# Two multi-query attention layers with residuals, pipelined over batches

A Trainium2 kernel in raw Bass, and a series of changes to it. Each change is traced through the code, then its result is given.

Each batch passes through two attention layers, and the pair of a layer and a batch is a unit; `run_units` interleaves them as A(0), A(1), B(0), A(2), B(1) and so on, with a `Fori` loop between static first and last bodies. Every engine runs its own stream of stages: the tensor engine projects, transposes and multiplies into eight PSUM banks (`Q` has three, `SP` two, `O` two, `Y` one), the scalar engine does copies, squares, logarithms and exponentials, the vector engine does statistics and softmax arithmetic, Pool adds masks and divides, and the sync engine moves data. Projections split each fp32 operand into a high and a low float32r part and add three products. Order comes from semaphores that count units or batches: `done` is a unit's number plus one, `prev` is its number, and `sdone` is its batch plus one.

## The inputs

The reference program's inputs, by name, type and shape:

~~~text
x: float32 [64, 128, 512]
fside_16xSxS_0: float32 [16, 128, 128]
cond_64: float32 [64, 64]
mask_BxS_bk0: bool [64, 128]
mask_BxS_bf1: bool [64, 128]
L0_cond_g_in: float32 [512]
L0_cond_null_attn_bias: float32 [16]
L0_cond_Wq: float32 [512, 1024]
L0_cond_Wkv: float32 [512, 128]
L0_cond_Wo: float32 [1024, 512]
L0_cond_g_out: float32 [512]
L1_cond_g_norm: float32 [512]
L1_cond_Wq: float32 [512, 1024]
L1_cond_Wkv: float32 [512, 128]
L1_cond_q_scale: float32 [64]
L1_cond_k_scale: float32 [64]
L1_cond_null_attn_bias: float32 [16]
L1_cond_w0: float32 [1, 512]
L1_cond_b0: float32 [512]
L1_cond_g0: float32 [512]
L1_cond_w1: float32 [512, 512]
L1_cond_b1: float32 [512]
L1_cond_g1: float32 [512]
L1_cond_w2: float32 [512, 16]
L1_cond_b2: float32 [16]
L1_cond_Wout: float32 [1024, 512]
L1_cond_g_out: float32 [512]
~~~

## The kernel

This version passes the check below.

~~~python
from contextlib import ExitStack
import concourse.bass as bass
from concourse import mybir
F32 = mybir.dt.float32
F32R = mybir.dt.float32r
U8 = mybir.dt.uint8
ALU = mybir.AluOpType
ACT = mybir.ActivationFunctionType
AX = mybir.AxisListType
P = 128
EPS = 1e-5
NEG = -1e38
NORM_FLOOR = 1e-24
NORM_SCALE = 2.0 ** 16
LN_NORM_ROOT = 8 * 0.6931471805599453
class Unit:
    def __init__(self, layer, batch, done, prev, same, sdone):
        self.layer, self.batch, self.done, self.prev, self.same, self.sdone = layer, batch, done, prev, same, sdone
def static_unit(layer, batch, nb):
    if layer == 0:
        u = 0 if batch == 0 else 2 * batch - 1
    else:
        u = 2 * batch + 2 if batch < nb - 1 else 2 * nb - 1
    return Unit(layer, batch, u + 1, u, batch, batch + 1)
def wait(eng, sem, value):
    if isinstance(value, int) and value <= 0:
        return
    eng.wait_ge(sem, value)
def wait_apart(eng, sem, value, passed):
    if not isinstance(value, int):
        eng.wait_ge(sem, value)
        eng.sem_inc(passed, 1)
    else:
        wait(eng, sem, value)
def run_units(eng, body, nb):
    A = lambda a: static_unit(0, a, nb)
    B = lambda b: static_unit(1, b, nb)
    body(A(0), None, None, None, True)
    body(A(1), A(0), None, B(0), True)
    with eng.Fori(2, nb - 1) as i:
        v = {0: i}
        for k in range(-3, 2):
            v[10 + k] = eng.snap(i * 2 + k)
        im1 = eng.snap(i - 1)
        im2 = eng.snap(i - 2)
        ip1 = eng.snap(i + 1)
        a = Unit(0, i, v[10], v[9], i, ip1)
        ap = Unit(0, im1, v[8], v[7], im1, i)
        bo = Unit(1, im2, v[9], v[8], im2, im1)
        bn = Unit(1, im1, v[11], v[10], im1, i)
        body(a, ap, bo, bn, True)
    body(A(nb - 1), A(nb - 2), B(nb - 3), B(nb - 2), False)
    body(None, A(nb - 1), B(nb - 2), B(nb - 1), False)
    body(None, None, B(nb - 1), None, False)
def build(nc, x, bias0, null_kv, keep0, keep1, L0, L1, out):
    NB, S, D = x.shape
    H = bias0.shape[0]
    INNER = L0["Wq"].shape[1]
    DH = INNER // H
    KC = D // P
    PAIRS = H // 2
    COLS = INNER + 2 * DH + H
    HG = 6
    QB = [(0, HG * DH), (HG * DH, 2 * HG * DH), (2 * HG * DH, COLS)]
    QH = [(0, HG), (HG, 2 * HG), (2 * HG, H)]
    Q2 = 2 * HG * DH
    KO, VO, SO = INNER - Q2, INNER - Q2 + DH, INNER - Q2 + 2 * DH
    CH = 4
    NCH = H // CH
    assert S == P and DH == 64 and COLS - Q2 <= 512 and D == 512
    ctx = ExitStack()
    with ctx:
        def sb(name, shape, dt=F32, where=ctx):
            return where.enter_context(nc.sbuf_tensor(name, shape, dt))
        def sem(name):
            return ctx.enter_context(nc.semaphore(name))
        psum = ctx.enter_context(nc.psum_tensor("psum", [P, 8, 512], F32))
        Q = [psum[:, b, :] for b in range(3)]
        SP = [psum[:, 3 + b, :] for b in range(2)]
        O = [psum[:, 5 + b, :] for b in range(2)]
        Y = psum[:, 7, :]
        w_hi = [sb(f"w_hi{n}", [P, KC, COLS], F32R) for n in range(2)]
        w_lo = [sb(f"w_lo{n}", [P, KC, COLS], F32R) for n in range(2)]
        wo_hi = [sb(f"wo_hi{n}", [P, PAIRS, D], F32R) for n in range(2)]
        wo_lo = [sb(f"wo_lo{n}", [P, PAIRS, D], F32R) for n in range(2)]
        bias = [sb(f"bias{n}", [P, H, S]) for n in range(2)]
        g_out = [sb(f"g_out{n}", [P, D]) for n in range(2)]
        null_bias = [sb(f"null_bias{n}", [P, H]) for n in range(2)]
        k_scale = [sb(f"k_scale{n}", [P, 1]) for n in range(2)]
        null_v = sb("null_v", [P, DH])
        null_v_col = sb("null_v_col", [P, 1])
        ident = sb("ident", [P, P])
        eps_col = sb("eps_col", [P, 1])
        root_col = sb("root_col", [P, 1])
        k_diag = sb("k_diag", [P, 2 * S])
        setup(nc, ctx, null_kv, bias0, L0, L1, dict(
            KC=KC, COLS=COLS, INNER=INNER, DH=DH, H=H, D=D, S=S, PAIRS=PAIRS, w_hi=w_hi, w_lo=w_lo, wo_hi=wo_hi, wo_lo=wo_lo,
            bias=bias, g_out=g_out, null_bias=null_bias, k_scale=k_scale, null_v=null_v, null_v_col=null_v_col, ident=ident,
            eps_col=eps_col, root_col=root_col, k_diag=k_diag, psum=psum))
        xa = sb("xa", [P, D])
        x_res = sb("x_res", [P, D])
        x1 = sb("x1", [P, D])
        x1_res = sb("x1_res", [P, D])
        x_out = sb("x_out", [P, D])
        xn = sb("xn", [P, D])
        x_hi = sb("x_hi", [P, D], F32R)
        x_lo = sb("x_lo", [P, D], F32R)
        q_sb = sb("q_sb", [P, INNER])
        q_t = sb("q_t", [P, INNER])
        k_dup = sb("k_dup", [P, 2, DH])
        v_diff = [sb(f"v_diff{n}", [P, DH]) for n in range(2)]
        s0 = [sb(f"s0_{n}", [P, H]) for n in range(2)]
        masked_bias = sb("masked_bias", [P, H, S])
        pad_neg = sb("pad_neg", [P, S])
        keep = [sb(f"keep{n}", [P, S], U8) for n in range(2)]
        probs = sb("probs", [P, H, S + 1])
        o_hi = sb("o_hi", [P, PAIRS * P], F32R)
        o_lo = sb("o_lo", [P, PAIRS * P], F32R)
        bn_in = sb("bn_in", [P, 6])
        mv_in = sb("mv_in", [P, 2])
        rstd_in = sb("rstd_in", [P, 1])
        ln_in = sb("ln_in", [P, 1])
        bn_out = sb("bn_out", [P, 6])
        mv_out = sb("mv_out", [P, 2])
        rstd_out = sb("rstd_out", [P, 1])
        ln_out = sb("ln_out", [P, 1])
        norm_sq = sb("norm_sq", [P, H + 1])
        norm_ln = sb("norm_ln", [P, H + 1])
        norm_inv = sb("norm_inv", [P, H + 1])
        neg_max = sb("neg_max", [P, H])
        den = sb("den", [P, H])
        den_inv = sb("den_inv", [P, H])
        xa_loaded, x_res_loaded = sem("xa_loaded"), sem("x_res_loaded")
        keep_loaded = [sem(f"keep_loaded{n}") for n in range(2)]
        x1_copied, out_stored = sem("x1_copied"), sem("out_stored")
        bn_in_done, mv_in_done, ln_in_done, rstd_in_done = (sem(n) for n in ("bn_in_done", "mv_in_done", "ln_in_done", "rstd_in_done"))
        xn_done, xt_done, x_hi_done, x_lo_done = (sem(n) for n in ("xn_done", "xt_done", "x_hi_done", "x_lo_done"))
        proj_done = [sem(f"proj_done{n}") for n in range(3)]
        q_ready = [sem(f"q_ready{n}") for n in range(3)]
        q_squared = [sem(f"q_squared{n}") for n in range(3)]
        norm_summed = [sem(f"norm_summed{n}") for n in range(3)]
        norm_floored = [sem(f"norm_floored{n}") for n in range(3)]
        norm_ln_done = [sem(f"norm_ln_done{n}") for n in range(3)]
        norm_inv_done = [sem(f"norm_inv_done{n}") for n in range(3)]
        k_ready, s0_scaled, s0_done = sem("k_ready"), sem("s0_scaled"), sem("s0_done")
        kt_done, k_diag_done = sem("kt_done"), sem("k_diag_done")
        qt_done = [sem(f"qt_done{n}") for n in range(2)]
        qt_copied = [sem(f"qt_copied{n}") for n in range(2)]
        pad_neg_done, masked_bias_done = sem("pad_neg_done"), sem("masked_bias_done")
        scores_done = [sem(f"scores_done{n}") for n in range(NCH)]
        s0_placed = sem("s0_placed")
        biased = [sem(f"biased{n}") for n in range(NCH)]
        max_done = [sem(f"max_done{n}") for n in range(NCH)]
        exp_done = [sem(f"exp_done{n}") for n in range(NCH)]
        den_inv_done = [sem(f"den_inv_done{n}") for n in range(NCH)]
        probs_done = [sem(f"probs_done{n}") for n in range(NCH)]
        pt_done = [sem(f"pt_done{n}") for n in range(NCH)]
        pt_copied = [sem(f"pt_copied{n}") for n in range(NCH)]
        values_done = [sem(f"values_done{n}") for n in range(2)]
        o_hi_done = [sem(f"o_hi_done{n}") for n in range(2)]
        o_lo_done = [sem(f"o_lo_done{n}") for n in range(2)]
        y_done, bn_out_done, mv_out_done, ln_out_done, rstd_out_done, y_read = (
            sem(n) for n in ("y_done", "bn_out_done", "mv_out_done", "ln_out_done", "rstd_out_done", "y_read"))
        layer_done = [sem(f"layer_done{n}") for n in range(2)]
        sp_passed, dve_passed, pool_passed = sem("sp_passed"), sem("dve_passed"), sem("pool_passed")
        block = ctx.enter_context(nc.Block())
        @block.sync
        def _(sp):
            def load_xa(batch):
                sp.dma_start(xa[:, :], x[batch]).then_inc(xa_loaded, 16)
            def load_keep(layer, batch):
                src = (keep0, keep1)[layer][batch]
                sp.dma_start(keep[layer][:, :], src.unsqueeze(0).to_broadcast([P, S])).then_inc(keep_loaded[layer], 16)
            load_xa(0)
            load_keep(0, 0)
            load_keep(1, 0)
            def body(a, a_prev, b_old, b_new, more):
                if a and more:
                    wait_apart(sp, xn_done, a.done, sp_passed)
                    load_xa(a.batch + 1)
                if a_prev:
                    wait_apart(sp, layer_done[0], a_prev.sdone, sp_passed)
                if a:
                    sp.dma_start(x_res[:, :], x[a.batch]).then_inc(x_res_loaded, 16)
                if a and more:
                    wait_apart(sp, pad_neg_done, a.done, sp_passed)
                    load_keep(0, a.batch + 1)
                if b_old:
                    wait_apart(sp, layer_done[1], b_old.sdone, sp_passed)
                    sp.dma_start(out[b_old.batch], x_out[:, :]).then_inc(out_stored, 16)
                if b_new:
                    sp.dma_start(x1_res[:, :], x1[:, :]).then_inc(x1_copied, 16)
                    if not (isinstance(b_new.batch, int) and b_new.batch == NB - 1):
                        wait_apart(sp, pad_neg_done, b_new.done, sp_passed)
                        load_keep(1, b_new.batch + 1)
            run_units(sp, body, NB)
            sp.wait_ge(out_stored, 16 * NB)
        @block.tensor
        def _(pe):
            def transpose_x(u):
                wait(pe, xn_done, u.done)
                wait(pe, k_diag_done, u.prev)
                for c in range(KC):
                    t = nc.tensor.transpose(Q[2][:, c * P:(c + 1) * P], xn[:, c * P:(c + 1) * P], ident[:, :])
                t.then_inc(xt_done, 1)
            def project(u):
                wait(pe, x_lo_done, u.done)
                for b in (2, 0, 1):
                    if b < 2:
                        wait(pe, qt_copied[b], u.prev)
                    lo, hi = QB[b]
                    n = 0
                    for xs, ws in ((x_hi, w_hi), (x_lo, w_hi), (x_hi, w_lo)):
                        for c in range(KC):
                            m = nc.tensor.matmul(Q[b][:, 0:hi - lo], xs[:, c * P:(c + 1) * P], ws[u.layer][:, c, lo:hi],
                                                 start=(n == 0), stop=(n == 3 * KC - 1))
                            n += 1
                    m.then_inc(proj_done[b], 1)
            def transpose_q(u):
                wait(pe, k_ready, u.done)
                wait(pe, q_ready[2], u.done)
                nc.tensor.transpose(Q[2][:, 0:P], k_dup[:, :, :].rearrange("p a d -> p (a d)"), ident[:, :]).then_inc(kt_done, 1)
                wait(pe, q_ready[0], u.done)
                wait(pe, q_ready[1], u.done)
                for j in range(PAIRS):
                    t = nc.tensor.transpose(Q[j // 4][:, (j % 4) * P:(j % 4 + 1) * P], q_sb[:, j * P:(j + 1) * P], ident[:, :])
                    if j % 4 == 3:
                        t.then_inc(qt_done[j // 4], 1)
            def scores(u):
                wait(pe, k_diag_done, u.done)
                wait(pe, qt_copied[0], u.done)
                wait(pe, qt_copied[1], u.done)
                for c in range(NCH):
                    if c < 2:
                        wait(pe, pt_copied[c + 2], u.prev)
                    else:
                        wait(pe, biased[c - 2], u.done)
                    for jj in range(2):
                        j = 2 * c + jj
                        m = nc.tensor.matmul(SP[c % 2][:, jj * 2 * S:(jj + 1) * 2 * S], q_t[:, j * P:(j + 1) * P], k_diag[:, :],
                                             start=True, stop=True)
                    m.then_inc(scores_done[c], 1)
            def transpose_p(u):
                for c in range(NCH):
                    wait(pe, probs_done[c], u.done)
                    wait(pe, biased[c + 2] if c < 2 else pt_copied[c - 2], u.done)
                    for h in range(CH):
                        t = nc.tensor.transpose(SP[c % 2][:, h * S:(h + 1) * S], probs[:, c * CH + h, 0:S], ident[:, :])
                    t.then_inc(pt_done[c], 1)
            def values(u):
                for g in range(2):
                    wait(pe, pt_copied[2 * g], u.done)
                    wait(pe, pt_copied[2 * g + 1], u.done)
                    wait(pe, o_lo_done[g], u.prev)
                    for par in range(2):
                        m = nc.tensor.matmul(O[g][par * DH:(par + 1) * DH, :], v_diff[u.layer][:, :],
                                             probs[:, 8 * g + par:8 * g + 8:2, 0:S], start=True, stop=True)
                    m.then_inc(values_done[g], 1)
            def project_out(u):
                wait(pe, y_read, u.prev)
                n = 0
                for g in range(2):
                    wait(pe, o_lo_done[g], u.done)
                    for os, ws in ((o_hi, wo_hi), (o_lo, wo_hi), (o_hi, wo_lo)):
                        for j in range(4 * g, 4 * g + 4):
                            m = nc.tensor.matmul(Y[:, 0:D], os[:, j * P:(j + 1) * P], ws[u.layer][:, j, :],
                                                 start=(n == 0), stop=(n == 3 * PAIRS - 1))
                            n += 1
                m.then_inc(y_done, 1)
            def body(a, a_prev, b_old, b_new, more):
                for stage, u in ((transpose_x, a), (scores, b_old), (project, a), (transpose_p, b_old), (transpose_q, a),
                                 (values, b_old), (scores, a), (project_out, b_old), (transpose_x, b_new), (transpose_p, a),
                                 (project, b_new), (values, a), (transpose_q, b_new), (project_out, a)):
                    if u:
                        stage(u)
            run_units(pe, body, NB)
        @block.scalar
        def _(act):
            def root(var, tmp, res, ready, between, finished, u):
                wait(act, ready, u.done)
                nc.scalar.activation(tmp, var, ACT.Ln, bias=eps_col[:, 0:1]).then_inc(between, 1)
                wait(act, between, u.done)
                nc.scalar.activation(res, tmp, ACT.Exp, scale=-0.5).then_inc(finished, 1)
            def rstd_of_input(u):
                root(mv_in[:, 1:2], ln_in[:, :], rstd_in[:, :], mv_in_done, ln_in_done, rstd_in_done, u)
            def rstd_of_output(u):
                root(mv_out[:, 1:2], ln_out[:, :], rstd_out[:, :], mv_out_done, ln_out_done, rstd_out_done, u)
            def split_x(u):
                wait(act, xt_done, u.done)
                nc.scalar.copy(x_hi[:, :], Q[2][:, :]).then_inc(x_hi_done, 1)
            def take_q(u):
                if u.layer == 0:
                    for b in (0, 1):
                        lo, hi = QH[b]
                        wait(act, proj_done[b], u.done)
                        nc.scalar.copy(q_sb[:, lo * DH:hi * DH], Q[b][:, 0:(hi - lo) * DH]).then_inc(q_ready[b], 1)
                    return
                def square(b):
                    lo, hi = QH[b]
                    wait(act, proj_done[b], u.done)
                    if b == 2:
                        nc.scalar.activation(k_dup[:, 0, :], Q[2][:, KO:KO + DH], ACT.Square,
                                             accum_out=norm_sq[:, H:H + 1])
                    nc.scalar.activation(q_sb[:, lo * DH:hi * DH], Q[b][:, 0:(hi - lo) * DH],
                                         ACT.Square).then_inc(q_squared[b], 1)
                def inverse_root(b):
                    lo, hi = QH[b]
                    hi += (b == 2)
                    wait(act, norm_floored[b], u.sdone)
                    nc.scalar.activation(norm_ln[:, lo:hi], norm_sq[:, lo:hi], ACT.Ln,
                                         scale=NORM_SCALE).then_inc(norm_ln_done[b], 1)
                    wait(act, norm_ln_done[b], u.sdone)
                    nc.scalar.activation(norm_inv[:, lo:hi], norm_ln[:, lo:hi], ACT.Exp, scale=-0.5,
                                         bias=root_col[:, 0:1]).then_inc(norm_inv_done[b], 1)
                square(2)
                square(0)
                inverse_root(2)
                square(1)
                inverse_root(0)
                inverse_root(1)
            def take_qt(u):
                for g in range(2):
                    wait(act, qt_done[g], u.done)
                    nc.scalar.copy(q_t[:, g * 512:(g + 1) * 512], Q[g][:, :]).then_inc(qt_copied[g], 1)
            def exponential(u):
                for c in range(NCH):
                    wait(act, max_done[c], u.done)
                    for h in range(c * CH, (c + 1) * CH):
                        e = nc.scalar.activation(probs[:, h, :], probs[:, h, :], ACT.Exp, bias=neg_max[:, h:h + 1],
                                                 accum_out=den[:, h:h + 1])
                    e.then_inc(exp_done[c], 1)
            def take_pt(u):
                for c in range(NCH):
                    wait(act, pt_done[c], u.done)
                    nc.scalar.copy(probs[:, c * CH:(c + 1) * CH, 0:S],
                                   SP[c % 2].rearrange("p (h s) -> p h s", h=CH)).then_inc(pt_copied[c], 1)
            def split_o(u):
                for g in range(2):
                    wait(act, values_done[g], u.done)
                    nc.scalar.activation(o_hi[:, g * 512:(g + 1) * 512], O[g], ACT.Identity,
                                         bias=null_v_col[:, 0:1]).then_inc(o_hi_done[g], 1)
            def body(a, a_prev, b_old, b_new, more):
                for stage, u in ((rstd_of_input, a), (split_x, a), (exponential, b_old), (rstd_of_output, a_prev), (take_q, a),
                                 (take_pt, b_old), (take_qt, a), (split_o, b_old), (rstd_of_input, b_new), (exponential, a),
                                 (split_x, b_new), (rstd_of_output, b_old), (take_pt, a), (take_q, b_new), (split_o, a),
                                 (take_qt, b_new)):
                    if u:
                        stage(u)
            run_units(act, body, NB)
        @block.vector
        def _(dve):
            def normalise(u):
                if u.layer == 0:
                    wait(dve, xa_loaded, u.sdone * 16)
                    src = xa
                else:
                    wait(dve, layer_done[0], u.sdone)
                    src = x1
                nc.vector.bn_stats(bn_in[:, :], src[:, :]).then_inc(bn_in_done, 1)
                wait_apart(dve, bn_in_done, u.done, dve_passed)
                nc.vector.bn_aggr(mv_in[:, :], bn_in[:, :]).then_inc(mv_in_done, 1)
                wait(dve, rstd_in_done, u.done)
                wait(dve, xt_done, u.prev)
                nc.vector.tensor_scalar(xn[:, :], src[:, :], mv_in[:, 0:1], rstd_in[:, 0:1], ALU.subtract,
                                        ALU.mult).then_inc(xn_done, 1)
            def split_x(u):
                wait(dve, x_hi_done, u.done)
                nc.vector.tensor_tensor(x_lo[:, :], Q[2][:, :], x_hi[:, :].bitcast(F32), ALU.subtract).then_inc(x_lo_done, 1)
            def take_kv(u):
                kv = Q[2]
                if u.layer == 0:
                    wait(dve, proj_done[2], u.done)
                else:
                    wait(dve, q_squared[2], u.sdone)
                nc.vector.tensor_tensor(v_diff[u.layer][:, :], kv[:, VO:VO + DH], null_v[:, :], ALU.subtract)
                if u.layer == 0:
                    nc.vector.tensor_tensor(s0[0][:, :], kv[:, SO:SO + H], null_bias[0][:, :], ALU.add)
                    nc.vector.tensor_copy(k_dup[:, :, :], kv[:, KO:KO + DH].unsqueeze(1).to_broadcast([P, 2, DH])).then_inc(k_ready, 1)
                    nc.vector.tensor_copy(q_sb[:, Q2:INNER], kv[:, 0:INNER - Q2]).then_inc(q_ready[2], 1)
                    return
                nc.vector.tensor_copy(s0[1][:, :], kv[:, SO:SO + H])
                def norms(b):
                    lo, hi = QH[b]
                    wait(dve, q_squared[b], u.sdone)
                    nc.vector.tensor_reduce(norm_sq[:, lo:hi], q_sb[:, lo * DH:hi * DH].rearrange("p (h d) -> p h d", d=DH),
                                            AX.X, ALU.add).then_inc(norm_summed[b], 1)
                    wait(dve, norm_summed[b], u.sdone)
                    hi += (b == 2)
                    nc.vector.tensor_scalar(norm_sq[:, lo:hi], norm_sq[:, lo:hi], NORM_FLOOR, None,
                                            ALU.max).then_inc(norm_floored[b], 1)
                def scale(b):
                    lo, hi = QH[b]
                    wait(dve, norm_inv_done[b], u.sdone)
                    nc.vector.tensor_tensor(q_sb[:, lo * DH:hi * DH].rearrange("p (h d) -> p h d", d=DH),
                                            Q[b][:, 0:(hi - lo) * DH].rearrange("p (h d) -> p h d", d=DH),
                                            norm_inv[:, lo:hi].unsqueeze(2).to_broadcast([P, hi - lo, DH]),
                                            ALU.mult).then_inc(q_ready[b], 1)
                norms(2)
                norms(0)
                wait(dve, norm_inv_done[2], u.sdone)
                nc.vector.tensor_scalar(k_dup[:, :, :], kv[:, KO:KO + DH].unsqueeze(1).to_broadcast([P, 2, DH]),
                                        norm_inv[:, H:H + 1], None, ALU.mult).then_inc(k_ready, 1)
                scale(2)
                norms(1)
                scale(0)
                scale(1)
                nc.vector.tensor_tensor(s0[1][:, :], s0[1][:, :], norm_inv[:, 0:H], ALU.mult).then_inc(s0_scaled, 1)
                wait(dve, s0_scaled, u.sdone)
                nc.vector.tensor_tensor(s0[1][:, :], s0[1][:, :], null_bias[1][:, :], ALU.add).then_inc(s0_done, 1)
            def take_kt(u):
                wait(dve, kt_done, u.done)
                nc.vector.tensor_scalar(k_diag[0:DH, 0:S], Q[2][0:DH, 0:S], k_scale[u.layer][0:DH, 0:1], None, ALU.mult)
                nc.vector.tensor_scalar(k_diag[DH:P, S:2 * S], Q[2][DH:P, 0:S], k_scale[u.layer][DH:P, 0:1], None,
                                        ALU.mult).then_inc(k_diag_done, 1)
            def softmax(u):
                def add_bias(c):
                    wait(dve, scores_done[c], u.done)
                    nc.vector.tensor_tensor(probs[:, c * CH:(c + 1) * CH, 0:S], SP[c % 2].rearrange("p (h s) -> p h s", h=CH),
                                            masked_bias[:, c * CH:(c + 1) * CH, :], ALU.add).then_inc(biased[c], 1)
                def row_max(c):
                    wait(dve, biased[c], u.done)
                    nc.vector.tensor_reduce(neg_max[:, c * CH:(c + 1) * CH], probs[:, c * CH:(c + 1) * CH, :], AX.X, ALU.max,
                                            negate=True).then_inc(max_done[c], 1)
                def inverse(c):
                    wait(dve, exp_done[c], u.done)
                    nc.vector.reciprocal(den_inv[:, c * CH:(c + 1) * CH], den[:, c * CH:(c + 1) * CH]).then_inc(den_inv_done[c], 1)
                wait(dve, scores_done[0], u.done)
                if u.layer == 1:
                    wait(dve, s0_done, u.sdone)
                nc.vector.tensor_copy(probs[:, :, S:S + 1], s0[u.layer][:, :].unsqueeze(2)).then_inc(s0_placed, 1)
                wait(dve, masked_bias_done, u.done)
                add_bias(0)
                wait(dve, s0_placed, u.done)
                row_max(0)
                add_bias(1)
                row_max(1)
                add_bias(2)
                row_max(2)
                inverse(0)
                add_bias(3)
                row_max(3)
                for c in range(1, NCH):
                    inverse(c)
            def split_o(u):
                for g in range(2):
                    wait(dve, o_hi_done[g], u.done)
                    nc.vector.scalar_tensor_tensor(o_lo[:, g * 512:(g + 1) * 512], O[g], null_v_col[:, 0:1],
                                                   o_hi[:, g * 512:(g + 1) * 512].bitcast(F32), ALU.add,
                                                   ALU.subtract).then_inc(o_lo_done[g], 1)
            def finish(u):
                dst, res = (x1, x_res) if u.layer == 0 else (x_out, x1_res)
                wait(dve, y_done, u.done)
                nc.vector.bn_stats(bn_out[:, :], Y[:, 0:D]).then_inc(bn_out_done, 1)
                wait_apart(dve, bn_out_done, u.done, dve_passed)
                nc.vector.bn_aggr(mv_out[:, :], bn_out[:, :]).then_inc(mv_out_done, 1)
                wait(dve, mv_out_done, u.done)
                if u.layer == 0:
                    wait(dve, x1_copied, u.same * 16)
                else:
                    wait(dve, out_stored, u.same * 16)
                nc.vector.scalar_tensor_tensor(dst[:, :], Y[:, 0:D], mv_out[:, 0:1], g_out[u.layer][:, :], ALU.subtract,
                                               ALU.mult).then_inc(y_read, 1)
                wait(dve, rstd_out_done, u.done)
                wait(dve, y_read, u.done)
                wait(dve, x_res_loaded if u.layer == 0 else x1_copied, u.sdone * 16)
                nc.vector.scalar_tensor_tensor(dst[:, :], dst[:, :], rstd_out[:, 0:1], res[:, :], ALU.mult,
                                               ALU.add).then_inc(layer_done[u.layer], 1)
            def body(a, a_prev, b_old, b_new, more):
                for stage, u in ((normalise, a), (split_x, a), (softmax, b_old), (finish, a_prev), (take_kv, a), (take_kt, a),
                                 (split_o, b_old), (normalise, b_new), (softmax, a), (split_x, b_new), (finish, b_old),
                                 (take_kv, b_new), (split_o, a), (take_kt, b_new)):
                    if u:
                        stage(u)
            run_units(dve, body, NB)
        @block.gpsimd
        def _(pool):
            def mask_bias(u):
                wait(pool, keep_loaded[u.layer], u.sdone * 16)
                wait_apart(pool, masked_bias_done, u.prev, pool_passed)
                nc.gpsimd.tensor_scalar(pad_neg[:, :], keep[u.layer][:, :], -NEG, NEG, ALU.mult, ALU.add).then_inc(pad_neg_done, 1)
                wait(pool, biased[NCH - 1], u.prev)
                wait(pool, pad_neg_done, u.done)
                nc.gpsimd.tensor_tensor(masked_bias[:, :, :], bias[u.layer][:, :, :],
                                        pad_neg[:, :].unsqueeze(1).to_broadcast([P, H, S]), ALU.add).then_inc(masked_bias_done, 1)
            def divide(u):
                for c in range(NCH):
                    wait(pool, den_inv_done[c], u.done)
                    nc.gpsimd.tensor_tensor(probs[:, c * CH:(c + 1) * CH, 0:S], probs[:, c * CH:(c + 1) * CH, 0:S],
                                            den_inv[:, c * CH:(c + 1) * CH].unsqueeze(2).to_broadcast([P, CH, S]),
                                            ALU.mult).then_inc(probs_done[c], 1)
            def body(a, a_prev, b_old, b_new, more):
                for stage, u in ((divide, b_old), (mask_bias, a), (divide, a), (mask_bias, b_new)):
                    if u:
                        stage(u)
            run_units(pool, body, NB)
def setup(nc, ctx, null_kv, bias0, L0, L1, v):
    KC, COLS, INNER, DH, H, D, S, PAIRS = (v[n] for n in ("KC", "COLS", "INNER", "DH", "H", "D", "S", "PAIRS"))
    w_hi, w_lo, wo_hi, wo_lo, bias, g_out, null_bias, k_scale = (
        v[n] for n in ("w_hi", "w_lo", "wo_hi", "wo_lo", "bias", "g_out", "null_bias", "k_scale"))
    null_v, null_v_col, ident, eps_col, root_col, k_diag, psum = (
        v[n] for n in ("null_v", "null_v_col", "ident", "eps_col", "root_col", "k_diag", "psum"))
    layers = (L0, L1)
    diagonals = nc.dram_tensor("diagonals", [H, 2 * S], F32, kind="Internal").ap()
    def row(ap, n):
        return ap.unsqueeze(0).to_broadcast([P, n])
    with ExitStack() as scratch:
        def sb(name, shape, dt=F32):
            return scratch.enter_context(nc.sbuf_tensor(name, shape, dt))
        def sem(name):
            return ctx.enter_context(nc.semaphore(name))
        raw = sb("raw", [P, 2, COLS])
        prod = sb("prod", [P, INNER])
        g_in = [sb(f"g_in{n}", [P, KC]) for n in range(2)]
        null_k = sb("null_k", [P, DH])
        null_k_unit = sb("null_k_unit", [P, DH])
        null_key = [sb(f"null_key{n}", [P, DH]) for n in range(2)]
        scale_row = sb("scale_row", [P, 2, DH])
        scale_col = sb("scale_col", [P, 2])
        nk_sq = sb("nk_sq", [P, DH])
        nk = sb("nk", [P, 4])
        rows = sb("rows", [P, 6, D])
        h = sb("h", [P, D])
        sig = sb("sig", [P, D])
        h_t = sb("h_t", [P, D])
        w1 = sb("w1", [P, KC, D])
        w2 = sb("w2", [P, KC, H])
        b2 = sb("b2", [P, H])
        bn = sb("bn", [P, 6])
        mv = sb("mv", [P, 2])
        rs = sb("rs", [P, 2])
        pos = sb("pos", [P, 1])
        neg_tile = sb("neg_tile", [H, S])
        flip = sb("flip", [P, P])
        diag_sb = sb("diag_sb", [P, H])
        diag_t = sb("diag_t", [H, S])
        small_loaded, mlp_loaded = sem("small_loaded"), sem("mlp_loaded")
        raw_loaded = [sem(f"raw_loaded{n}") for n in range(2)]
        raw_read, hi_done = sem("raw_read"), sem("hi_done")
        ident_zero, ident_done, flip_done = sem("ident_zero"), sem("ident_done"), sem("flip_done")
        pool_done, causal_done = sem("pool_done"), sem("causal_done")
        dve_step, act_step, pe_step = sem("dve_step"), sem("act_step"), sem("pe_step")
        diag_stored, diag_loaded = sem("diag_stored"), sem("diag_loaded")
        small = []
        for n, L in enumerate(layers):
            small += [(g_in[n][:, :], L["g_in"].rearrange("(c p) -> p c", p=P)), (g_out[n][:, :], row(L["g_out"], D)),
                      (null_bias[n][:, :], row(L["null_bias"], H))]
        small += [(null_k[:, :], row(null_kv[0], DH)), (null_v[:, :], row(null_kv[1], DH))]
        for e in range(2):
            half = slice(e * DH, (e + 1) * DH)
            small += [(null_v_col[half, :], null_kv[1].unsqueeze(1)), (scale_col[half, 0:1], L1["q_scale"].unsqueeze(1)),
                      (scale_col[half, 1:2], L1["k_scale"].unsqueeze(1))]
        small += [(scale_row[:, 0, :], row(L1["q_scale"], DH)), (scale_row[:, 1, :], row(L1["k_scale"], DH)),
                  (bias[0][:, :, :], bias0.rearrange("h q k -> q h k"))]
        mlp = [(rows[:, n, :], row(L1[k], D)) for n, k in enumerate(("w0", "b0", "g0", "b1", "g1"))]
        mlp += [(w1[:, :, :], L1["w1"].rearrange("(c p) n -> p c n", p=P)), (w2[:, :, :], L1["w2"].rearrange("(c p) n -> p c n", p=P)),
                (b2[:, :], row(L1["b2"], H))]
        pieces = [("in", n, c) for n in range(2) for c in range(KC)] + [("out", n, c) for n in range(2) for c in range(PAIRS // 2)]
        with nc.Block() as block:
            marks = {}
            split_ready, diag_computed, flipped = sem("split_ready"), sem("diag_computed"), sem("flipped")
            def piece_aps(i, kind, n, c):
                if kind == "in":
                    return raw[:, i % 2, :], w_hi[n][:, c, :], w_lo[n][:, c, :]
                flat = lambda t: t[n][:, 2 * c:2 * c + 2, :].rearrange("p a d -> p (a d)")
                return raw[:, i % 2, 0:2 * D], flat(wo_hi), flat(wo_lo)
            @block.vector
            def _(dve):
                V = nc.vector
                count = [0]
                def step(ins, mark=None):
                    ins.then_inc(dve_step, 1)
                    count[0] += 1
                    dve.wait_ge(dve_step, count[0])
                    marks[mark] = count[0]
                step(V.memset(k_diag[:, :], 0.0))
                step(V.memset(eps_col[:, :], EPS))
                step(V.memset(root_col[:, :], LN_NORM_ROOT))
                step(V.memset(k_scale[0][:, :], DH ** -0.5))
                dve.wait_ge(small_loaded, 16 * len(small))
                step(V.scalar_tensor_tensor(k_scale[1][:, :], scale_col[:, 0:1], 8.0, scale_col[:, 1:2], ALU.mult, ALU.mult))
                step(V.tensor_scalar(null_key[0][:, :], null_k[:, :], DH ** -0.5, None, ALU.mult))
                step(V.tensor_tensor(nk_sq[:, :], null_k[:, :], null_k[:, :], ALU.mult))
                step(V.tensor_reduce(nk[:, 0:1], nk_sq[:, :], AX.X, ALU.add))
                step(V.tensor_scalar(nk[:, 1:2], nk[:, 0:1], NORM_FLOOR, None, ALU.max), "null key's norm")
                dve.wait_ge(act_step, 2)
                step(V.tensor_scalar(null_k_unit[:, :], null_k[:, :], nk[:, 3:4], None, ALU.mult))
                step(V.scalar_tensor_tensor(nk_sq[:, :], scale_row[:, 0, :], 8.0, scale_row[:, 1, :], ALU.mult, ALU.mult))
                step(V.tensor_tensor(null_key[1][:, :], null_k_unit[:, :], nk_sq[:, :], ALU.mult))
                dve.wait_ge(mlp_loaded, 16 * len(mlp))
                dve.wait_ge(pool_done, 2)
                step(V.tensor_scalar(h[:, :], rows[:, 0, :], pos[:, 0:1], None, ALU.mult))
                step(V.tensor_tensor(h[:, :], h[:, :], rows[:, 1, :], ALU.add))
                def norm_silu(layer, gain):
                    step(V.bn_stats(bn[:, :], h[:, :]))
                    step(V.bn_aggr(mv[:, :], bn[:, :]), f"statistics {layer}")
                    step(V.scalar_tensor_tensor(h[:, :], h[:, :], mv[:, 0:1], gain, ALU.subtract, ALU.mult))
                    dve.wait_ge(act_step, 4 + 3 * layer)
                    step(V.tensor_scalar(h[:, :], h[:, :], rs[:, 1:2], None, ALU.mult), f"normed {layer}")
                    dve.wait_ge(act_step, 5 + 3 * layer)
                    step(V.tensor_scalar(sig[:, :], sig[:, :], 1.0, None, ALU.add))
                    step(V.reciprocal(sig[:, :], sig[:, :]))
                    step(V.tensor_tensor(h[:, :], h[:, :], sig[:, :], ALU.mult), f"silu {layer}")
                norm_silu(0, rows[:, 2, :])
                dve.wait_ge(pe_step, 1)
                step(V.tensor_copy(h_t[:, :], psum[:, 0, :]), "silu^T 0")
                dve.wait_ge(pe_step, 2)
                step(V.tensor_tensor(h[:, :], psum[:, 1, :], rows[:, 3, :], ALU.add))
                norm_silu(1, rows[:, 4, :])
                dve.wait_ge(pe_step, 3)
                step(V.tensor_copy(h_t[:, :], psum[:, 0, :]), "silu^T 1")
                dve.wait_ge(pe_step, 4)
                step(V.tensor_tensor(diag_sb[:, :], psum[:, 1, 0:H], b2[:, :], ALU.add), "diagonals")
                dve.wait_ge(pe_step, 5)
                V.tensor_copy(diag_t[:, :], psum[0:H, 2, 0:S]).then_inc(diag_computed, 1)
                for i, (kind, n, c) in enumerate(pieces):
                    dve.wait_ge(raw_loaded[i % 2], 32 * (i // 2 + 1))
                    src, hi, lo = piece_aps(i, kind, n, c)
                    w = raw[:, i % 2, :]
                    if kind == "in":
                        step(V.tensor_scalar(w[:, 0:INNER + 2 * DH], w[:, 0:INNER + 2 * DH], g_in[n][:, c:c + 1], None, ALU.mult))
                        step(V.tensor_tensor(prod[:, :].rearrange("p (h d) -> p h d", d=DH), w[:, 0:INNER].rearrange("p (h d) -> p h d", d=DH),
                                             null_key[n][:, :].unsqueeze(1).to_broadcast([P, H, DH]), ALU.mult))
                        step(V.tensor_reduce(w[:, INNER + 2 * DH:COLS], prod[:, :].rearrange("p (h d) -> p h d", d=DH), AX.X, ALU.add))
                    V.engine_nop().then_inc(split_ready, 1)
                    dve.wait_ge(hi_done, i + 1)
                    V.tensor_tensor(lo, src, hi.bitcast(F32), ALU.subtract).then_inc(raw_read, 1)
                dve.wait_ge(raw_read, len(pieces))
            @block.sync
            def _(sp):
                for dst, src in small:
                    sp.dma_start(dst, src, allow_slow_non_contiguous=True).then_inc(small_loaded, 16)
                for i, (kind, n, c) in enumerate(pieces):
                    if i >= 2:
                        sp.wait_ge(raw_read, i - 1)
                    L, slot = layers[n], i % 2
                    if kind == "in":
                        sp.dma_start(raw[:, slot, 0:INNER], L["Wq"][c * P:(c + 1) * P, :]).then_inc(raw_loaded[slot], 16)
                        sp.dma_start(raw[:, slot, INNER:INNER + 2 * DH], L["Wkv"][c * P:(c + 1) * P, :]).then_inc(raw_loaded[slot], 16)
                    else:
                        for k in range(2):
                            j = 2 * c + k
                            sp.dma_start(raw[:, slot, k * D:(k + 1) * D], L["Wo"][j * P:(j + 1) * P, :]).then_inc(raw_loaded[slot], 16)
            @block.scalar
            def _(act):
                for dst, src in mlp:
                    act.dma_start(dst, src).then_inc(mlp_loaded, 16)
                count = [0]
                def step(need, ins_of):
                    act.wait_ge(dve_step, marks[need])
                    ins_of().then_inc(act_step, 1)
                    count[0] += 1
                    act.wait_ge(act_step, count[0])
                step("null key's norm", lambda: nc.scalar.activation(nk[:, 2:3], nk[:, 1:2], ACT.Ln, scale=NORM_SCALE))
                step("null key's norm", lambda: nc.scalar.activation(nk[:, 3:4], nk[:, 2:3], ACT.Exp, scale=-0.5, bias=root_col[:, 0:1]))
                for layer in range(2):
                    step(f"statistics {layer}", lambda: nc.scalar.activation(rs[:, 0:1], mv[:, 1:2], ACT.Ln, bias=eps_col[:, 0:1]))
                    step(f"statistics {layer}", lambda: nc.scalar.activation(rs[:, 1:2], rs[:, 0:1], ACT.Exp, scale=-0.5))
                    step(f"normed {layer}", lambda: nc.scalar.activation(sig[:, :], h[:, :], ACT.Exp, scale=-1.0))
                for i, (kind, n, c) in enumerate(pieces):
                    act.wait_ge(split_ready, i + 1)
                    src, hi, _ = piece_aps(i, kind, n, c)
                    nc.scalar.copy(hi, src).then_inc(hi_done, 1)
                act.wait_ge(diag_computed, 1)
                act.dma_start(diagonals[:, 0:S], diag_t[:, :]).then_inc(diag_stored, 16)
                act.dma_start(diagonals[:, S:2 * S], neg_tile[:, :]).then_inc(diag_stored, 16)
                act.wait_ge(diag_stored, 32)
                act.dma_start(bias[1][:, :, :], bass.AP(diagonals.tensor, 0, [[1, P], [2 * S, H], [1, S]])).then_inc(diag_loaded, 16)
                for c in range(4):
                    act.wait_ge(flipped, c + 1)
                    nc.scalar.copy(bias[1][:, 4 * c:4 * c + 4, :], psum[:, 3 + c, :].rearrange("p (h s) -> p h s", h=4))
            @block.gpsimd
            def _(pool):
                nc.gpsimd.memset(ident[:, :], 0.0).then_inc(ident_zero, 1)
                pool.wait_ge(ident_zero, 1)
                nc.gpsimd.affine_select(out=ident[:, :], in_=ident[:, :], compare_op=ALU.not_equal, fill=1.0, base=0,
                                        pattern=[[-1, P]], channel_multiplier=1).then_inc(ident_done, 1)
                nc.gpsimd.memset(flip[:, :], 0.0).then_inc(ident_zero, 1)
                pool.wait_ge(ident_zero, 2)
                nc.gpsimd.affine_select(out=flip[:, :], in_=flip[:, :], compare_op=ALU.not_equal, fill=1.0, base=1 - S,
                                        pattern=[[1, P]], channel_multiplier=1).then_inc(flip_done, 1)
                nc.gpsimd.iota(pos[:, :], pattern=[[0, 1]], base=S - 1, channel_multiplier=-1,
                               allow_small_or_imprecise_dtypes=True).then_inc(pool_done, 1)
                nc.gpsimd.memset(neg_tile[:, :], NEG).then_inc(pool_done, 1)
                pool.wait_ge(small_loaded, 16 * len(small))
                nc.gpsimd.affine_select(out=bias[0][:, :, :], in_=bias[0][:, :, :], compare_op=ALU.is_ge, fill=NEG, base=0,
                                        pattern=[[0, H], [-1, S]], channel_multiplier=1).then_inc(causal_done, 1)
                pool.wait_ge(causal_done, 1)
            @block.tensor
            def _(pe):
                pe.wait_ge(ident_done, 1)
                def transposed_h(layer):
                    pe.wait_ge(dve_step, marks[f"silu {layer}"])
                    for c in range(KC):
                        t = nc.tensor.transpose(psum[:, 0, c * P:(c + 1) * P], h[:, c * P:(c + 1) * P], ident[:, :])
                    t.then_inc(pe_step, 1)
                transposed_h(0)
                pe.wait_ge(dve_step, marks["silu^T 0"])
                for c in range(KC):
                    m = nc.tensor.matmul(psum[:, 1, :], h_t[:, c * P:(c + 1) * P], w1[:, c, :], start=(c == 0), stop=(c == KC - 1))
                m.then_inc(pe_step, 1)
                transposed_h(1)
                pe.wait_ge(dve_step, marks["silu^T 1"])
                for c in range(KC):
                    m = nc.tensor.matmul(psum[:, 1, 0:H], h_t[:, c * P:(c + 1) * P], w2[:, c, :], start=(c == 0), stop=(c == KC - 1))
                m.then_inc(pe_step, 1)
                pe.wait_ge(dve_step, marks["diagonals"])
                nc.tensor.transpose(psum[0:H, 2, 0:S], diag_sb[:, :], ident[:, :]).then_inc(pe_step, 1)
                pe.wait_ge(flip_done, 1)
                pe.wait_ge(diag_loaded, 16)
                for c in range(4):
                    nc.tensor.matmul(psum[:, 3 + c, :], flip[:, :], bias[1][:, 4 * c:4 * c + 4, :].rearrange("p h s -> p (h s)"),
                                     start=True, stop=True).then_inc(flipped, 1)
_COMMON = ["x", "fside_16xSxS_0", "cond_64", "mask_BxS_bk0", "mask_BxS_bf1"]
_L0 = {"g_in": "g_in", "null_bias": "null_attn_bias", "Wq": "Wq", "Wkv": "Wkv", "Wo": "Wo", "g_out": "g_out"}
_L1 = {"g_in": "g_norm", "null_bias": "null_attn_bias", "Wq": "Wq", "Wkv": "Wkv", "Wo": "Wout", "g_out": "g_out",
       "q_scale": "q_scale", "k_scale": "k_scale", "w0": "w0", "b0": "b0", "g0": "g0", "w1": "w1", "b1": "b1", "g1": "g1",
       "w2": "w2", "b2": "b2"}
def kernel(**inputs):
    import numpy as _np
    import concourse.bacc as _bacc
    from concourse import mybir as _mybir
    from concourse.bass_utils import run_bass_kernel_spmd as _run
    nc = _bacc.Bacc("TRN2", target_bir_lowering=False, num_devices=1,
                    dynamic_dma_scratch_size=1024)
    arrays = {}
    def give(name):
        a = _np.ascontiguousarray(inputs[name])
        if a.dtype == _np.bool_:
            a = a.view(_np.uint8)
        if name == "L1_cond_w0":
            a = a.reshape(-1)
        arrays[f"in_{name}_dram"] = a
        return nc.dram_tensor(f"in_{name}_dram", a.shape, _mybir.dt.from_np(a.dtype), kind="ExternalInput").ap()
    x, bias0, null_kv, keep0, keep1 = (give(n) for n in _COMMON)
    L0 = {k: give("L0_cond_" + n) for k, n in _L0.items()}
    L1 = {k: give("L1_cond_" + n) for k, n in _L1.items()}
    out = nc.dram_tensor("out_0_dram", inputs["x"].shape, F32, kind="ExternalOutput").ap()
    build(nc, x, bias0, null_kv, keep0, keep1, L0, L1, out)
    r = _run(nc, [arrays], core_ids=[0])
    return r.results[0]["out_0_dram"]
~~~

## The check

Each version is built for the chip and then run in the instruction-level simulator with its race detector on. The run must end, and the outputs must be finite and agree with the reference within bounds. A version can fail by a data race (a PSUM bank conflict among them), a semaphore race, a deadlock, NaN or inf, wrong values, a read of memory that it has not written, or a refusal by the build. The simulator fills memory that was never written with NaN and refuses most reads of bytes that still belong to an earlier tile.

## Change 1, to the kernel above

This one passes the check and is taken as given; a later change starts from it.

~~~diff
--- before.py
+++ after.py
@@ -183,15 +183,15 @@
                 if a:
                     sp.dma_start(x_res[:, :], x[a.batch]).then_inc(x_res_loaded, 16)
                 if a and more:
-                    wait_apart(sp, pad_neg_done, a.done, sp_passed)
+                    wait(sp, pad_neg_done, a.done)
                     load_keep(0, a.batch + 1)
                 if b_old:
-                    wait_apart(sp, layer_done[1], b_old.sdone, sp_passed)
+                    wait(sp, layer_done[1], b_old.sdone)
                     sp.dma_start(out[b_old.batch], x_out[:, :]).then_inc(out_stored, 16)
                 if b_new:
                     sp.dma_start(x1_res[:, :], x1[:, :]).then_inc(x1_copied, 16)
                     if not (isinstance(b_new.batch, int) and b_new.batch == NB - 1):
-                        wait_apart(sp, pad_neg_done, b_new.done, sp_passed)
+                        wait(sp, pad_neg_done, b_new.done)
                         load_keep(1, b_new.batch + 1)
             run_units(sp, body, NB)
             sp.wait_ge(out_stored, 16 * NB)
~~~

## Change 2, to the kernel above

~~~diff
--- before.py
+++ after.py
@@ -451,7 +451,7 @@
                 dst, res = (x1, x_res) if u.layer == 0 else (x_out, x1_res)
                 wait(dve, y_done, u.done)
                 nc.vector.bn_stats(bn_out[:, :], Y[:, 0:D]).then_inc(bn_out_done, 1)
-                wait_apart(dve, bn_out_done, u.done, dve_passed)
+                wait(dve, bn_out_done, u.done)
                 nc.vector.bn_aggr(mv_out[:, :], bn_out[:, :]).then_inc(mv_out_done, 1)
                 wait(dve, mv_out_done, u.done)
                 if u.layer == 0:
@@ -476,7 +476,7 @@
         def _(pool):
             def mask_bias(u):
                 wait(pool, keep_loaded[u.layer], u.sdone * 16)
-                wait_apart(pool, masked_bias_done, u.prev, pool_passed)
+                wait(pool, masked_bias_done, u.prev)
                 nc.gpsimd.tensor_scalar(pad_neg[:, :], keep[u.layer][:, :], -NEG, NEG, ALU.mult, ALU.add).then_inc(pad_neg_done, 1)
                 wait(pool, biased[NCH - 1], u.prev)
                 wait(pool, pad_neg_done, u.done)
~~~

The wait on `bn_out_done` in `finish` and the wait on `masked_bias_done` in `mask_bias` become plain `wait` calls, without the `dve_passed` and `pool_passed` increments. Two things are to be checked: whether `bn_aggr` reads `bn_out` only after `bn_stats` has written it, and whether `mask_bias` rewrites `pad_neg` only after the previous unit's `tensor_tensor` has finished reading it.

`finish` runs for A(0), A(1), B(0), A(2), B(1) in that order, and each call's `bn_stats` writes `bn_out` and raises `bn_out_done` by 1. In the trip `i` = 2 the calls are for A(1), with `done` = `v[8]` = 2, and B(0), with `done` = `v[9]` = 3; they are the second and third calls. `wait(dve, bn_out_done, u.done)` still issues `eng.wait_ge` in front of `bn_aggr`, so this unit's `bn_stats` has completed. The Trainium skill's page "VectorE: DVE Perf Modes" lists such a semaphore among the remedies for a stale read after a write on that engine; the increment that followed the wait carried none of this order.

In `mask_bias` the `tensor_tensor` reads `pad_neg` and raises `masked_bias_done` once per unit. `u.prev` is the number of earlier units: in the trip `i` = 2, A(2) waits for `v[9]` = 3 and B(1) for `v[10]` = 4. The `tensor_scalar` that rewrites `pad_neg` follows that wait, so every earlier reader is done. For unit 0 the value is 0, and there is no earlier reader.

Verdict: it passes the check.

Result: the version passed the check.

## Change 3, to the kernel above

This one passes the check and is taken as given; a later change starts from it.

~~~diff
--- before.py
+++ after.py
@@ -37,7 +37,8 @@
     B = lambda b: static_unit(1, b, nb)
     body(A(0), None, None, None, True)
     body(A(1), A(0), None, B(0), True)
-    with eng.Fori(2, nb - 1) as i:
+    body(A(2), A(1), B(0), B(1), True)
+    with eng.Fori(3, nb - 1) as i:
         v = {0: i}
         for k in range(-3, 2):
             v[10 + k] = eng.snap(i * 2 + k)
@@ -357,7 +358,7 @@
                     wait(dve, layer_done[0], u.sdone)
                     src = x1
                 nc.vector.bn_stats(bn_in[:, :], src[:, :]).then_inc(bn_in_done, 1)
-                wait_apart(dve, bn_in_done, u.done, dve_passed)
+                wait(dve, bn_in_done, u.done)
                 nc.vector.bn_aggr(mv_in[:, :], bn_in[:, :]).then_inc(mv_in_done, 1)
                 wait(dve, rstd_in_done, u.done)
                 wait(dve, xt_done, u.prev)
@@ -725,8 +726,6 @@
     arrays = {}
     def give(name):
         a = _np.ascontiguousarray(inputs[name])
-        if a.dtype == _np.bool_:
-            a = a.view(_np.uint8)
         if name == "L1_cond_w0":
             a = a.reshape(-1)
         arrays[f"in_{name}_dram"] = a
~~~

## Change 4, on top of change 1

This one passes the check and is taken as given; a later change starts from it.

~~~diff
--- before.py
+++ after.py
@@ -176,10 +176,10 @@
             load_keep(1, 0)
             def body(a, a_prev, b_old, b_new, more):
                 if a and more:
-                    wait_apart(sp, xn_done, a.done, sp_passed)
+                    wait(sp, xn_done, a.done)
                     load_xa(a.batch + 1)
                 if a_prev:
-                    wait_apart(sp, layer_done[0], a_prev.sdone, sp_passed)
+                    wait(sp, layer_done[0], a_prev.sdone)
                 if a:
                     sp.dma_start(x_res[:, :], x[a.batch]).then_inc(x_res_loaded, 16)
                 if a and more:
~~~

## Change 5, on top of change 3

This one passes the check and is taken as given; a later change starts from it.

~~~diff
--- before.py
+++ after.py
@@ -358,7 +358,7 @@
                     wait(dve, layer_done[0], u.sdone)
                     src = x1
                 nc.vector.bn_stats(bn_in[:, :], src[:, :]).then_inc(bn_in_done, 1)
-                wait(dve, bn_in_done, u.done)
+                wait_apart(dve, bn_in_done, u.done, dve_passed)
                 nc.vector.bn_aggr(mv_in[:, :], bn_in[:, :]).then_inc(mv_in_done, 1)
                 wait(dve, rstd_in_done, u.done)
                 wait(dve, xt_done, u.prev)
~~~

## Change 6, on top of change 4

~~~diff
--- before.py
+++ after.py
@@ -26,12 +26,6 @@
     if isinstance(value, int) and value <= 0:
         return
     eng.wait_ge(sem, value)
-def wait_apart(eng, sem, value, passed):
-    if not isinstance(value, int):
-        eng.wait_ge(sem, value)
-        eng.sem_inc(passed, 1)
-    else:
-        wait(eng, sem, value)
 def run_units(eng, body, nb):
     A = lambda a: static_unit(0, a, nb)
     B = lambda b: static_unit(1, b, nb)
@@ -162,7 +156,6 @@
         y_done, bn_out_done, mv_out_done, ln_out_done, rstd_out_done, y_read = (
             sem(n) for n in ("y_done", "bn_out_done", "mv_out_done", "ln_out_done", "rstd_out_done", "y_read"))
         layer_done = [sem(f"layer_done{n}") for n in range(2)]
-        sp_passed, dve_passed, pool_passed = sem("sp_passed"), sem("dve_passed"), sem("pool_passed")
         block = ctx.enter_context(nc.Block())
         @block.sync
         def _(sp):
@@ -290,7 +283,7 @@
                 nc.scalar.copy(x_hi[:, :], Q[2][:, :]).then_inc(x_hi_done, 1)
             def take_q(u):
                 if u.layer == 0:
-                    for b in (0, 1):
+                    for b in (2, 0, 1):
                         lo, hi = QH[b]
                         wait(act, proj_done[b], u.done)
                         nc.scalar.copy(q_sb[:, lo * DH:hi * DH], Q[b][:, 0:(hi - lo) * DH]).then_inc(q_ready[b], 1)
@@ -357,7 +350,7 @@
                     wait(dve, layer_done[0], u.sdone)
                     src = x1
                 nc.vector.bn_stats(bn_in[:, :], src[:, :]).then_inc(bn_in_done, 1)
-                wait_apart(dve, bn_in_done, u.done, dve_passed)
+                wait(dve, bn_in_done, u.done)
                 nc.vector.bn_aggr(mv_in[:, :], bn_in[:, :]).then_inc(mv_in_done, 1)
                 wait(dve, rstd_in_done, u.done)
                 wait(dve, xt_done, u.prev)
@@ -368,15 +361,11 @@
                 nc.vector.tensor_tensor(x_lo[:, :], Q[2][:, :], x_hi[:, :].bitcast(F32), ALU.subtract).then_inc(x_lo_done, 1)
             def take_kv(u):
                 kv = Q[2]
-                if u.layer == 0:
-                    wait(dve, proj_done[2], u.done)
-                else:
-                    wait(dve, q_squared[2], u.sdone)
+                wait(dve, proj_done[2], u.done)
                 nc.vector.tensor_tensor(v_diff[u.layer][:, :], kv[:, VO:VO + DH], null_v[:, :], ALU.subtract)
                 if u.layer == 0:
                     nc.vector.tensor_tensor(s0[0][:, :], kv[:, SO:SO + H], null_bias[0][:, :], ALU.add)
                     nc.vector.tensor_copy(k_dup[:, :, :], kv[:, KO:KO + DH].unsqueeze(1).to_broadcast([P, 2, DH])).then_inc(k_ready, 1)
-                    nc.vector.tensor_copy(q_sb[:, Q2:INNER], kv[:, 0:INNER - Q2]).then_inc(q_ready[2], 1)
                     return
                 nc.vector.tensor_copy(s0[1][:, :], kv[:, SO:SO + H])
                 def norms(b):
@@ -451,7 +440,7 @@
                 dst, res = (x1, x_res) if u.layer == 0 else (x_out, x1_res)
                 wait(dve, y_done, u.done)
                 nc.vector.bn_stats(bn_out[:, :], Y[:, 0:D]).then_inc(bn_out_done, 1)
-                wait_apart(dve, bn_out_done, u.done, dve_passed)
+                wait(dve, bn_out_done, u.done)
                 nc.vector.bn_aggr(mv_out[:, :], bn_out[:, :]).then_inc(mv_out_done, 1)
                 wait(dve, mv_out_done, u.done)
                 if u.layer == 0:
@@ -476,7 +465,7 @@
         def _(pool):
             def mask_bias(u):
                 wait(pool, keep_loaded[u.layer], u.sdone * 16)
-                wait_apart(pool, masked_bias_done, u.prev, pool_passed)
+                wait(pool, masked_bias_done, u.prev)
                 nc.gpsimd.tensor_scalar(pad_neg[:, :], keep[u.layer][:, :], -NEG, NEG, ALU.mult, ALU.add).then_inc(pad_neg_done, 1)
                 wait(pool, biased[NCH - 1], u.prev)
                 wait(pool, pad_neg_done, u.done)
~~~

The change removes `wait_apart` and its semaphores, moves the layer 0 copy of `q_sb[:, Q2:INNER]` to `take_q`, and makes `take_kv` wait on `proj_done[2]` for both layers. Two things are to be checked: whether scalar and vector accesses to bank `Q[2]` are kept apart, and whether `transpose_q` overwrites `Q[2]` only after both engines have read it.

`bias0` is `fside_16xSxS_0`, so H is 16 and, with DH 64, block 2 of `QH` is heads 12 to 15. Layer 0 of `take_q` now starts with b = 2: the scalar engine waits for `proj_done[2]` and copies `Q[2][:, 0:256]` into `q_sb`. `take_kv` waits for `proj_done[2]` too, then reads the same bank into `v_diff`, `s0[0]` and `k_dup`. In A(0) one increment of `proj_done[2]` releases both engines, and it is the only wait between `split_x` and the scalar copy. That copy can read bank 2 while the `k_dup` copy reads it, both on 128 partitions. The Trainium skill's PSUM page counts two engines' reads of one bank and quadrant as a collision that returns wrong data.

`transpose_q` waits for `k_ready`, on layer 0's last vector read, and for `q_ready[2]`, on the scalar copy, before it overwrites `Q[2]`; that place holds.

A second fault lies in layer 1, where `square(2)` and `take_kv` also start on `proj_done[2]` together. B(0) is unit 2, so A(0) races first.

Verdict: it fails with a data race.

Result: the version failed with a data race.

~~~text
PsumBankConflict: PSUM bank conflict (core 0): Activation READ(psum) and the earlier DVE READ(psum) both use PSUM bank 2, partitions 0-31, and nothing orders them: the earlier instruction is DVE instruction #96 and engine Activation is only synchronized with DVE instructions through #93. Two engines may not access one 2048-byte PSUM bank within the same 32-partition quadrant at the same time, reads included and whether or not their bytes overlap (here partitions 0-127 on DVE and 0-127 on Activation): the bank is one single-ported RAM per partition and the hardware does not arbitrate. On trn2 the NEFF runs to completion and NRT reports TRAINIUM_NC_ERROR_TYPE_PSUM_COLLISION (NRT_EXEC_COMPLETED_WITH_ERR, code 1004), a colliding read can return corrupted data and a colliding Activation or DVE write is mostly dropped; measured for every pairing of a PE write, an Activation read or write and a DVE read or write in one block, clean across quadrants and across banks. Order the two with a semaphore wait, or put them on different banks. (neuron-cc's scheduler fences such pairs, in a pass concourse does not run; Tile serializes the accesses to each PSUM bank.)
[cut]
~~~

## Change 7, on top of change 5

~~~diff
--- before.py
+++ after.py
@@ -192,7 +192,7 @@
                 if b_new:
                     sp.dma_start(x1_res[:, :], x1[:, :]).then_inc(x1_copied, 16)
                     if not (isinstance(b_new.batch, int) and b_new.batch == NB - 1):
-                        wait_apart(sp, pad_neg_done, b_new.done, sp_passed)
+                        wait(sp, pad_neg_done, b_new.done)
                         load_keep(1, b_new.batch + 1)
             run_units(sp, body, NB)
             sp.wait_ge(out_stored, 16 * NB)
@@ -291,7 +291,7 @@
                 nc.scalar.copy(x_hi[:, :], Q[2][:, :]).then_inc(x_hi_done, 1)
             def take_q(u):
                 if u.layer == 0:
-                    for b in (0, 1):
+                    for b in (2, 0, 1):
                         lo, hi = QH[b]
                         wait(act, proj_done[b], u.done)
                         nc.scalar.copy(q_sb[:, lo * DH:hi * DH], Q[b][:, 0:(hi - lo) * DH]).then_inc(q_ready[b], 1)
~~~

The sync engine's wait on `pad_neg_done` before `load_keep(1, ...)` becomes a plain `wait`, and layer 0 of `take_q` also copies block 2. Two things are to be checked: whether writes to `q_sb[:, Q2:INNER]` are ordered and `q_ready[2]` rises once per unit, and whether `keep[1]` is reloaded only after `mask_bias` has read it.

With 16 heads (`fside_16xSxS_0`) of 64, `Q2` is 768. Layer 0 of `take_kv` waits for `proj_done[2]` and ends with a vector copy of `kv[:, 0:INNER - Q2]` to `q_sb[:, Q2:INNER]`, raising `q_ready[2]`. `take_q` with b = 2 waits for the same `proj_done[2]`, then copies `Q[2][:, 0:256]` to columns 768 to 1023 of `q_sb` on the scalar engine, raising `q_ready[2]` again. In A(0) one increment releases both engines, so the two copies can read bank 2 on all 128 partitions together. The Trainium skill's PSUM page names that a collision, reads included.

The pair also writes the same 256 columns of `q_sb` unordered, and `q_ready[2]` stands at 2 after A(0), which already meets the wait of A(1). The bank is met first, because each copy reads `Q[2]` before it writes or signals.

`keep[1]` is safe: in the trip `i` = 3, `b_new` is B(2), the seventh unit, and the wait is for `pad_neg_done` at `v[11]` = 7. The race is on bank 2.

Verdict: it fails with a data race.

Result: the version failed with a data race.

~~~text
PsumBankConflict: PSUM bank conflict (core 0): Activation READ(psum) and the earlier DVE READ(psum) both use PSUM bank 2, partitions 0-31, and nothing orders them: the earlier instruction is DVE instruction #97 and engine Activation is only synchronized with DVE instructions through #93. Two engines may not access one 2048-byte PSUM bank within the same 32-partition quadrant at the same time, reads included and whether or not their bytes overlap (here partitions 0-127 on DVE and 0-127 on Activation): the bank is one single-ported RAM per partition and the hardware does not arbitrate. On trn2 the NEFF runs to completion and NRT reports TRAINIUM_NC_ERROR_TYPE_PSUM_COLLISION (NRT_EXEC_COMPLETED_WITH_ERR, code 1004), a colliding read can return corrupted data and a colliding Activation or DVE write is mostly dropped; measured for every pairing of a PE write, an Activation read or write and a DVE read or write in one block, clean across quadrants and across banks. Order the two with a semaphore wait, or put them on different banks. (neuron-cc's scheduler fences such pairs, in a pass concourse does not run; Tile serializes the accesses to each PSUM bank.)
[cut]
~~~
